# A change to a kernel

A Trainium2 kernel in raw Bass. Each change is traced through the code before it is run; then its result is given, and at the end why.

## The inputs

From the reference program:

~~~python
kernel_name = 'mk_adj_preln_d4_adj_r2_2b8be6'
~~~

The reference program's inputs, by name, type and shape:

~~~text
x: float32 [4096, 128]
adj: float32 [4096, 4096]
L0_gnn_gat_W: float32 [3, 128, 128]
L0_gnn_gat_a: float32 [3, 256, 1]
L0_gnn_edge_Wih: float32 [384, 128]
L0_gnn_edge_Whh: float32 [384, 128]
L0_gnn_edge_bih: float32 [384]
L0_gnn_edge_bhh: float32 [384]
L0_gnn_node_Wih: float32 [384, 128]
L0_gnn_node_Whh: float32 [384, 128]
L0_gnn_node_bih: float32 [384]
L0_gnn_node_bhh: float32 [384]
L1_gnn_weight: float32 [128, 128]
L1_gnn_bias: float32 [128]
L2_gnn_W: float32 [128, 128]
L2_gnn_attn_src: float32 [1, 128]
L2_gnn_attn_dst: float32 [1, 128]
L3_gnn_evals: float32 [4096]
L3_gnn_t: float32 [1]
~~~

## The kernel

This version passes the check below. Parts that the changes do not touch are left out, as marked.

~~~python
from contextlib import ExitStack, nullcontext
import concourse.bass as bass
from concourse import mybir
F32 = mybir.dt.float32
BF16 = mybir.dt.bfloat16
I32 = mybir.dt.int32
ALU = mybir.AluOpType
ACT = mybir.ActivationFunctionType
AX = mybir.AxisListType
P = 128
N = 4096
C = 128
T = N // P
CH = 512
Q = N // CH
B = CH // P
G = T // B
SLOT = B * CH
HALF = N // 2
HEADS = 3
N_LOADS = 18
STEPS = 2 * T
HRING = 5
FAR = 3e38
BIG = 1e30
FAR_UNIT = 2.0 ** 64
STEEP = 2.0 ** 126
# ... lines 28 to 35 left out
class Chain:
    def __init__(self, engine, sem):
        self.engine, self.sem, self.at, self.n = engine, sem, 0, 0
# ... lines 39 to 45 left out
    def enter(self, i, per):
        self.kept, self.per = self.at + self.n, per
        self.at, self.n = i * per + self.kept, 0
    def leave(self, times):
        assert self.n == self.per, (self.n, self.per)
        self.at, self.n = self.kept + times * self.per, 0
class Count:
    def __init__(self):
        self.at, self.n = 0, 0
# ... lines 55 to 57 left out
    def enter(self, i, per):
        self.kept, self.per = self.at + self.n, per
        self.at, self.n = i * per + self.kept, 0
    def leave(self, times):
        assert self.n == self.per, (self.n, self.per)
        self.at, self.n = self.kept + times * self.per, 0
def s_flat(s, i):
    return s[:, 3 * i:3 * i + 3, :].rearrange("p a t -> p (a t)")
def build(nc, x, adj, adjT, diag, gatW, gatWT, gata, wih, whh, bih, bhh, w1, bias1, w2, att_s, att_d,
          evals, t_in, ident_in, notI_in, sel_in, out):
    PASS_EDGES, PASS_MAX, PASS_HYP, PASS_GATMAX, PASS_SPEC, PASS_BACK = range(6)
    used = [8 * p + 8 * (p > PASS_MAX) for p in range(6)]
    ctx = ExitStack()
    with ctx:
# ... lines 72 to 76 left out
        arena = sb("arena", [P, 189 * 256])
        def at(kb, *dims, dt=F32):
            n = 1
            for d in dims:
                n *= d
            words = n if dt == F32 else n // 2
            start = int(kb * 256)
            v = arena[:, start:start + words]
            if dt != F32:
                v = v.bitcast(dt)
            if len(dims) == 1:
                return v
            names = "abcd"[:len(dims)]
            return v.rearrange(f"p ({' '.join(names)}) -> p {' '.join(names)}", **dict(zip(names, dims)))
        ring = [at(8 * s, SLOT) for s in range(G)]
        ring_all = at(0, G * SLOT)
        groups = [r.rearrange("p (b i) -> p b i", b=B) for r in ring]
        X = at(64, T, C)
        R = 80
# ... lines 96 to 104 left out
        V, VR = at(R + 90, T, 2 * HEADS), at(R + 91, T, 2 * HEADS)
# ... lines 106 to 108 left out
        sup_c = at(R + 107, CH)
        rows = at(R + 80, P)[0:HEADS * T, :]
        e_bc = at(R + 32, 2 * HEADS, HALF)
        no_edge, not_positive_edge = (at(R + 80 + 4 * i, HALF, dt=BF16) for i in range(2))
        signed_e = at(R + 88, HALF)
        logits = [at(R + 16, HALF), at(R + 24, HALF), at(R + 96, HALF)]
# ... lines 115 to 117 left out
        probs = [at(o, HALF) for o in probs_at]
        nm_at = ((R + 16, R + 24, R + 8), (40, 48, 56))
        nm_bc = [[at(o, HALF) for o in row] for row in nm_at]
        supT = at(R + 32, N)
        attT = [at(R + 8, HALF), at(R + 56, HALF)]
# ... lines 123 to 125 left out
        junk = at(R + 86, B, C)
        M1 = at(R + 32, T, C)
        TMP = at(R + 48, T, C)
        ACC = at(R + 64, T, C)
        chunk = at(R + 80, CH)
        src_bc = at(R + 16, N)
# ... lines 132 to 138 stand in the diff
        den_c = at(R + 106, CH)
        gat_p = [at(R + o, HALF) for o in (16, 24, 82, 90)]
        ident = sb("ident", [P, P])
        not_i = sb("not_i", [P, P], BF16)
        sel = sb("sel", [P, 8])
        wx = [sb(f"wih{i}", [P, 3 * C]) for i in range(2)]
# ... lines 145 to 153 left out
        dg = sb("dg", [P, T])
# ... lines 155 to 159 left out
        nmx = sb("nmx", [P, G * HEADS])
        nmf = sb("nmf", [P, 3, HEADS * T])
        s = sb("s", [P, 19, T])
        s4 = sb("s4", [P, 13, B])
        bn, mv = sb("bn", [P, B, 6]), sb("mv", [P, B, 2])
        ln = sb("ln", [P, 4, B])
        ones = sb("ones", [P, 1])
        sup_d = nc.dram_tensor("sup_d", (P, CH + N), F32, kind="Internal").ap()
# ... lines 168 to 173 stand in the diff
            squares_ready dve_chain signed_chain plain_chain edges_scaled blocks_cleared edge_cols_copied
            ln_var ln_sd h_ready tiles_turned turn_copied u_ready v_ready v_copied v19_ready masks_ready diagonal_ready
            support_copied support_stored edges_summed edges_ready edges_stored edge_cols_turned flag_ready
            e_broadcast logits_ready logits_used row_max_final den_scaled den_ready nm_turned nm_rows_ready
            nm_stored hw_ready hw_copied probs_ready probs_free heads_ready exponents_ready att_copied
# ... lines 179 to 186 stand in the diff
        loaded = [sem(f"tile_loaded{i}") for i in range(G)]
        gat_loaded = [sem(f"gat_loaded{i}") for i in range(G)]
        nm_loaded = [sem(f"nm_loaded{i}") for i in range(2)]
        heads_loaded = [sem(f"heads_loaded{i}") for i in range(HRING)]
        cells_loaded = [sem(f"cells_loaded{i}") for i in range(Q // 2)]
        x_loaded = [sem(f"x_loaded{i}") for i in range(4)]
        freed = [sem(f"tile_freed{i}") for i in range(G)]
        x_v = x.rearrange("(t p) c -> p t c", p=P)
        out_v = out.rearrange("(t p) c -> p t c", p=P)
        natural = adj.rearrange("(r p) j -> p r j", p=P)
        streams = {PASS_EDGES: adjT, PASS_HYP: adjT, PASS_SPEC: adj, PASS_BACK: adjT}
        def diagonal_blocks(slot):
            step = CH + P
            return arena[:, slot * SLOT:slot * SLOT + B * step].rearrange("p (b k) -> p b k", k=step)[:, :, 0:P]
        def settle(engine, name):
            engine.sem_inc(S[name], 1)
        block = ctx.enter_context(nc.Block())
        @block.sync
# ... lines 205 to 212 stand in the diff
                sp.dma_start(dst, src).then_inc(S["first_loaded"], 16)
            for g in range(G):
                sp.sem_inc(freed[g], 1)
            for p in range(6):
                if p == PASS_MAX:
                    v = adjT.rearrange("(t p) i -> p t i", p=P)
                    for half in range(2):
                        with sp.Fori(0, 4) as i:
                            for g in range(G):
                                n = used[p] + half * 8 + g // 4 + 1
                                for slot, dst, src in (
                                        (g % 4, ring[g % 4], natural[:, bass.ds(i * G + g, 1), half * HALF:(half + 1) * HALF]
                                         .rearrange("p r j -> p (r j)")),
                                        (4 + g % 4, groups[4 + g % 4], v[:, B * g:B * g + B, bass.ds(i * CH + half * 4 * CH, CH)])):
                                    sp.wait_ge(freed[slot], i * 2 + n)
                                    sp.dma_start(dst, src).then_inc(loaded[slot], 16)
                    for n in range(STEPS):
                        half, t, slot = n // T, n % T, n % HRING
                        if n < HRING:
                            sp.wait_ge(freed[slot], used[PASS_HYP] + 1)
                        else:
                            sp.wait_ge(S["heads_ready"], HEADS * (n - HRING + 1))
                        sp.dma_start(ring[slot], adjT[t * P:(t + 1) * P, half * HALF:(half + 1) * HALF])\
# ... lines 236 to 247 stand in the diff
                            sp.wait_ge(freed[slot], used[PASS_SPEC] + 1)
                        else:
                            sp.wait_ge(S["gat_w_ready"], n - G + 1)
                        sp.dma_start(ring[slot], adjT[t * P:(t + 1) * P, half * HALF:(half + 1) * HALF])\
                            .then_inc(gat_loaded[slot], 16)
                else:
                    v = streams[p].rearrange("(t p) i -> p t i", p=P)
                    if p == PASS_SPEC:
                        for g in range(G):
                            sp.wait_ge(S["gat_w_ready"], STEPS - G + g + 1)
                            sp.dma_start(groups[g], v[:, B * g:B * g + B, 0:CH]).then_inc(loaded[g], 16)
                    with sp.Fori(1 if p == PASS_SPEC else 0, Q) as q:
                        for g in range(G):
                            load(p, q, g, v[:, B * g:B * g + B, bass.ds(q * CH, CH)])
        @block.gpsimd
        def _(pool):
            pool.memset(ones[:], 1.0).then_inc(S["ones_ready"], 1)
            for name, n in (("logits_used", 3), ("probs_free", 4)):
                for _ in range(n):
                    pool.engine_nop().then_inc(S[name], 1)
            loads = [(sel[:], sel_in), (gw, gatW), (w1s[:], w1), (w2s[:], w2),
                     (avec[:, 0, :], bias1), (avec[:, 1, :], att_s), (avec[:, 2, :], att_d),
                     (dg[:], diag), (ev[:], evals), (tv[:], t_in)]
# ... lines 271 to 273 left out
            for dst, src in loads:
                pool.dma_start(dst, src).then_inc(S["const_loaded"], 16)
            pool.wait_ge(S["turn_copied"], G)
            pool.dma_start(hT_d, HT).then_inc(S["hT_stored"], 16)
# ... lines 278 to 283 left out
            def broadcast(first_row, half, place, signal):
                for h in range(HEADS):
                    pool.dma_start(e_bc[:, place * HEADS + h, :],
                                   e_d[first_row + h, half * HALF:(half + 1) * HALF].partition_broadcast(P))\
                        .then_inc(S[signal], 16)
            broadcast(0, 0, 0, "e_broadcast")
            with pool.If(any_negative):
                broadcast(HEADS, 0, 1, "second_broadcast")
            with pool.Else():
                broadcast(0, 1, 1, "second_broadcast")
            for half in range(2):
                if half:
                    with pool.If(any_negative):
                        pool.wait_ge(S["logits_ready"], 4 * G * HEADS)
# ... lines 298 to 309 stand in the diff
            pool.dma_start(nm_d, rows[:]).then_inc(S["nm_stored"], 16)
            pool.wait_ge(S["nm_stored"], 16)
            pool.wait_ge(S["logits_used"], 2 * T * HEADS + 3)
            nm_v = nm_d.rearrange("(h t) p -> h (t p)", h=HEADS)
            for half in range(2):
                for h in range(HEADS):
                    if half == 0 and h == HEADS - 1:
                        pool.wait_ge(S["hw_turned"], G)
                    if half == 1:
                        pool.wait_ge(freed[5 + h], used[PASS_HYP] + 1)
                    pool.dma_start(nm_bc[half][h], nm_v[h, half * HALF:(half + 1) * HALF].partition_broadcast(P))\
                        .then_inc(nm_loaded[half], 16)
            pool.wait_ge(S["probs_free"], HEADS * T + 4)
            pool.wait_ge(S["hT_stored"], 16)
# ... lines 324 to 326 left out
            pool.wait_ge(S["probs_free"], HEADS * STEPS + 4)
            pool.wait_ge(S["support_stored"], 16 * Q)
            for i in range(Q // 2):
                pool.dma_start(supT[:, pieces[i]], sup_d[:, CH + 2 * i * CH:CH + 2 * (i + 1) * CH]).then_inc(cells_loaded[i], 16)
# ... lines 331 to 337 left out
            for half, signal in enumerate(("src_broadcast", "src_second_broadcast")):
                pool.dma_start(src_bc[:, half * HALF:(half + 1) * HALF],
# ... lines 340 to 345 left out
            for piece, signal in ((slice(0, HALF), "first_dst_loaded"), (slice(HALF, N), "dst_loaded")):
                for h in range(2):
                    pool.dma_start(dst_all[h][:, piece], dst_v[h, piece].partition_broadcast(P)).then_inc(S[signal], 16)
            pool.memset(den_c, 0.0).then_inc(S["den_cleared"], 1)
            with pool.Fori(0, Q) as q:
                pool.wait_ge(S["ready_to_store"], q + 1)
                settle(pool, "pool_settled")
                pool.dma_start(out_v[:, bass.ds(q * B, B), :], X[:, bass.ds(q * B, B), :]).then_inc(S["out_stored"], 16)
            pool.wait_ge(S["out_stored"], 16 * Q)
        @block.tensor
        def _(pe):
            pe.wait_ge(S["first_loaded"], 64)
            pe.wait_ge(S["ones_ready"], 1)
            turned = [0]
            def turn(l):
                for k in range(G):
# ... lines 362 to 364 left out
                    for b in range(B):
                        last = pe.transpose(banks[turned[0] % 2][:, b * P:(b + 1) * P], H[:, B * k + b, :], ident[:])
# ... lines 367 to 378 left out
            def product(p, u, stationary, grows=None):
                def product_chunk(q, grows):
                    for g in range(G):
                        pe.wait_ge(loaded[g], q * 16 + 16 * (used[p] + 1))
                        if grows:
                            pe.wait_ge(grows[0], grows[1] + g + 1)
                        for b in range(B):
                            last = pe.matmul(banks[0][:], stationary[:, B * g + b, :], groups[g][:, b, :],
                                             start=(g == 0 and b == 0), stop=(g == G - 1 and b == B - 1))
                        last.then_inc(freed[g], 1)
# ... lines 389 to 391 left out
                with pe.Fori(1 if grows else 0, Q) as q:
# ... lines 393 to 414 left out
            with pe.Fori(0, Q) as q:
                for g in range(G):
# ... lines 417 to 423 left out
                    last.then_inc(freed[g], 1)
                pe.wait_ge(S["sums_copied"], q * 2 + 2)
            def add_parts(q, i):
                part = sums[:, bass.ds(q * CH, CH)]
                pe.matmul(banks[2 * i][0:4, :], sel[:, 0:4], part, start=True, stop=True)
                pe.matmul(banks[2 * i + 1][0:3, :], sel[:, 4:7], part, start=True, stop=True).then_inc(S["edges_summed"], 1)
# ... lines 430 to 443 left out
            pe.sem_inc(S["support_copied"], 1)
            for q in range(Q):
                pe.wait_ge(S["support_copied"], q + 1)
                for g in range(G):
                    pe.wait_ge(loaded[4 + g % 4], 16 * (used[PASS_MAX] + 2 * q + g // 4 + 1))
                    if g == q:
                        pe.wait_ge(S["diagonal_ready"], q + 1)
# ... lines 451 to 453 left out
                    last.then_inc(freed[4 + g % 4], 1)
            pe.wait_ge(S["den_ready"], 2)
            pe.transpose(banks[0][0:HEADS * T, 0:P], nmf[:, 2, :], ident[:]).then_inc(S["nm_turned"], 1)
            pe.wait_ge(S["support_copied"], Q + 1)
# ... lines 458 to 482 left out
            def gates(q, cell):
# ... lines 484 to 491 left out
                half, part = q // B, slice(q % B * CH, (q % B + 1) * CH)
# ... lines 493 to 525 left out
            def hyperbolic(q, first):
                if not first:
                    pe.wait_ge(S["chunk_evacuated"], q)
                for g in range(G):
# ... lines 530 to 535 left out
                    pe.wait_ge(loaded[g], q * 16 + 16 * (used[PASS_HYP] + 1))
# ... lines 537 to 539 left out
                    last.then_inc(freed[g], 1)
# ... lines 541 to 547 left out
            pe.transpose(banks[2][0:T, 0:P], s[:, 9, :], ident[:]).then_inc(S["gat_cols_turned"], 1)
# ... lines 549 to 561 left out
            def turn_denominators(half):
                pe.wait_ge(S["den_out"], half + 1)
                if half:
                    pe.wait_ge(S["acc_used"], half)
                for k in range(B):
                    last = pe.transpose(banks[4][:, k * P:(k + 1) * P], den_c[:, k * P:(k + 1) * P], ident[:])
                last.then_inc(S["den_turned"], 1)
            for n in range(STEPS):
# ... lines 570 to 575 left out
                pe.wait_ge(S["gat_w_ready"], n + 1)
# ... lines 577 to 582 left out
                for b in range(B):
                    last = pe.matmul(banks[den_banks[half]][32 * b:32 * b + 1, :], ones[:], buf[:, b * CH:(b + 1) * CH],
                                     start=first, stop=end)
                last.then_inc(S["gat_w_free"], 1)
# ... lines 587 to 593 left out
        def _(act):
# ... lines 595 to 601 left out
            def evacuate(q, p, u):
                act.wait_ge(freed[G - 1], q + (used[p] + 2))
# ... lines 604 to 616 left out
            with act.Fori(0, Q) as q:
                act.wait_ge(freed[G - 1], q + 2)
                act.activation(sums[0:VC, bass.ds(q * CH, CH)], banks[3][0:VC, :], ACT.Copy).then_inc(S["sums_copied"], 1)
                act.activation(sums[NEG0:NEG0 + VC, bass.ds(q * CH, CH)], banks[4][NEG0:NEG0 + VC, :], ACT.Copy)\
                    .then_inc(S["sums_copied"], 1)
            for q in range(Q):
# ... lines 623 to 625 left out
                act.activation(slope_p[q % 2][0:4, :], banks[2 * (q % 2)][0:4, :], ACT.Copy, scale=SLOPE)\
                    .then_inc(S["edges_sloped"], 1)
                act.activation(slope_m[q % 2][0:3, :], banks[2 * (q % 2) + 1][0:3, :], ACT.Copy, scale=SLOPE)\
# ... lines 629 to 640 left out
            row_tanh(s, 14, 14)
            for part in range(4):
                with act.Fori(0, 2) as i:
                    for g in range(G):
                        if g % 2 == 0:
                            slot = (g + 1) % 4
# ... lines 647 to 652 stand in the diff
                        for h in range(HEADS):
                            k = HEADS * g + h
                            act.wait_ge(S["logits_ready"], i * (G * HEADS) + (2 * part * G * HEADS + k + 1))
                            col = DEN.rearrange("p a n -> p (a n)")[:, bass.ds(i * (G * HEADS) + (2 * part * G * HEADS + k), 1)]
                            act.activation(logits[k % 3], logits[k % 3], ACT.Exp, bias=nmx[:, k:k + 1], scale=-1.0,
                                           accum_out=col).then_inc(S["logits_used"], 1)
                        if g in (1, 6):
                            with act.If(i) if part == 0 else nullcontext():
                                if g == 1:
                                    act.wait_ge(freed[G - 1], i * 2 + (used[PASS_MAX] + 4 * part + 1))
                                    act.activation(sup_c, banks[2][:], ACT.Copy).then_inc(S["support_copied"], 1)
                                else:
                                    act.wait_ge(S["support_stored"], i * 16 + 2 * part * 16)
                                    settle(act, "act_settled")
            act.wait_ge(freed[G - 1], used[PASS_HYP] + 1)
            act.activation(sup_c, banks[2][:], ACT.Copy).then_inc(S["support_copied"], 1)
            act.wait_ge(S["row_max_final"], 1)
            act.activation(s_flat(s, 0), s_flat(s, 0), ACT.Exp).then_inc(S["den_scaled"], 1)
            act.activation(s_flat(s, 1), s_flat(s, 1), ACT.Exp).then_inc(S["den_scaled"], 1)
            act.wait_ge(S["den_ready"], 1)
            act.activation(nmf[:, 1, :], nmf[:, 1, :], ACT.Ln).then_inc(S["den_scaled"], 1)
            act.wait_ge(S["nm_turned"], 1)
            act.activation(rows[:], banks[0][0:HEADS * T, 0:P], ACT.Copy).then_inc(S["nm_rows_ready"], 1)
            for t in range(T):
                act.wait_ge(S["hw_ready"], t + 1)
                act.activation(hW[:, t, :], banks[1 + t % 2][:, 0:HEADS * C], ACT.Copy).then_inc(S["hw_copied"], 1)
            act.wait_ge(S["flag_ready"], 1)
            signed = act.value_load(flag_i[NEG0:NEG0 + 1, 0:1], min_val=0, max_val=1)
            def copy_heads(half):
                act.wait_ge(S["probs_free"], HEADS * T * (half + 1) + 4)
                for b in range(B):
                    last = act.activation(attT[half][:, b * CH:(b + 1) * CH], banks[B * half + b][:], ACT.Copy, scale=1.0 / HEADS)
                last.then_inc(S["att_copied"], 1)
            for k in range(HEADS * STEPS):
# ... lines 687 to 692 left out
                else:
# ... lines 694 to 696 left out
                    act.activation(probs[k % 4], arena[:, bass.ds(signed * (own - plain) + plain, HALF)], ACT.Relu,
                                   bias=ecol[:, t, 7:8], scale=-1.0).then_inc(S["depths_ready"], 1)
                    act.wait_ge(S["depths_ready"], k // HEADS + 1)
                    act.activation(probs[k % 4], probs[k % 4], ACT.Exp, scale=-1.0).then_inc(S["probs_ready"], 1)
# ... lines 701 to 703 left out
            def scale_chunk(q):
# ... lines 705 to 707 left out
                for b in range(B):
                    last = act.activation(x_add[:, b * C:(b + 1) * C], banks[3][:, b * C:(b + 1) * C], ACT.Copy,
                                          scale=dg[:, B * q + b:B * q + b + 1])
                last.then_inc(S["gru_scaled"], 1)
            def relu_chunk(q):
                act.wait_ge(S["ln_factors"], q + 1)
                for b in range(B):
                    t = B * q + b
                    last = act.activation(H[:, t, :], X[:, t, :], ACT.Relu, bias=ln[:, 2, b:b + 1], scale=ln[:, 1, b:b + 1])
# ... lines 717 to 727 left out
            for q in range(Q):
                for cell in range(2):
# ... lines 730 to 733 left out
                    act.activation(gr[cell], bank[0][:], ACT.Tanh, bias=bsum[:, cell, 0:1], scale=0.5).then_inc(S["gate_r"], 1)
                    act.activation(gz[cell], bank[1][:], ACT.Tanh, bias=bsum[:, cell, 1:2], scale=0.5).then_inc(S["gate_z"], 1)
# ... lines 736 to 740 left out
                    act.activation(gn[cell], gt[cell], ACT.Tanh, bias=bi[:, cell, 2:3]).then_inc(S["gate_n"], 1)
# ... lines 742 to 769 left out
            with act.Fori(0, Q) as q:
                for c, per in ((roots, 2), (tanhs, 2), (logs, 1)):
                    c.enter(q, per)
# ... lines 773 to 779 left out
                root(2, q)
                act.wait_ge(S["tiles_turned"], q + (2 * G + 1))
                act.activation(hT4, banks[5][:], ACT.Copy).then_inc(S["turn_copied"], 1)
                act.wait_ge(S["mx_done"], q + (G + 1))
                act.activation(M2[:, bass.ds(q * B, B), :].rearrange("p b c -> p (b c)"), banks[6][:], ACT.Copy)\
                    .then_inc(S["mx_copied"], 1)
            for c in (roots, tanhs, logs):
# ... lines 787 to 804 stand in the diff
            act.wait_ge(S["first_dst_loaded"], 32)
            def slopes(n):
                half, t = n // T, n % T
                if n >= 4:
                    act.wait_ge(S["gat_w_free"], n - 3)
                if n == T:
                    act.wait_ge(S["dst_loaded"], 32)
                act.activation(gat_p[n % 4], dst_all[1][:, half * HALF:(half + 1) * HALF], ACT.Identity, scale=1.0,
                               bias=s[:, 8, t:t + 1]).then_inc(S["gat_slope_ready"], 1)
            def copy_out(half):
                act.wait_ge(S["gat_w_free"], T * (half + 1))
# ... lines 816 to 820 left out
            def copy_denominators(half):
                if half:
                    act.wait_ge(S["den_turned"], half)
                else:
                    act.wait_ge(S["den_cleared"], 1)
                for b in range(B):
                    last = act.activation(den_c[32 * b:32 * b + 1, :], banks[(4, 1)[half]][32 * b:32 * b + 1, :], ACT.Copy)
                last.then_inc(S["den_out"], 1)
# ... lines 829 to 832 left out
            def store_denominators(half):
                act.wait_ge(S["den_turned"], half + 1)
# ... lines 835 to 838 left out
            for n in range(STEPS):
                if n + 2 < STEPS:
                    slopes(n + 2)
                act.wait_ge(S["gat_logit_ready"], n + 1)
                act.activation(gat_p[n % 4], gat_p[n % 4], ACT.Exp).then_inc(S["gat_exp_ready"], 1)
# ... lines 844 to 856 left out
            with act.Fori(0, Q // 2) as qq:
                for q in (qq * 2, qq * 2 + 1):
                    act.wait_ge(S["exp_in"], q + 1)
                    flat = TMP[:, bass.ds(q * B, B), :].rearrange("p b c -> p (b c)")
                    act.activation(flat, flat, ACT.Exp).then_inc(S["exp_out"], 1)
            with act.Fori(0, Q // 2) as qq:
                for q in (qq * 2, qq * 2 + 1):
                    root(3, q)
                    act.wait_ge(S["ln_factors"], q + (Q + 1))
                    for b in range(B):
                        x_row, h_row = (a[:, bass.ds(q * B + b, 1), :].rearrange("p b c -> p (b c)") for a in (X, H))
                        last = act.activation(h_row, x_row, ACT.Relu, bias=ln[:, 2, b:b + 1], scale=ln[:, 1, b:b + 1])
                    last.then_inc(S["h_ready"], 1)
                    act.wait_ge(S["h_ready"], q + (3 * G + 1))
            act.wait_ge(S["exp_in"], Q + 1)
            act.activation(s[:, 7, :], s[:, 7, :], ACT.Exp).then_inc(S["exp_out"], 1)
            act.wait_ge(S["exp_out"], Q + 1)
            with act.Fori(0, Q) as q:
                evacuate(q, PASS_SPEC, 2)
                for b in range(B):
                    last = act.activation(M1[:, bass.ds(q * B + b, 1), :].rearrange("p b c -> p (b c)"),
                                          banks[1][:, b * C:(b + 1) * C], ACT.Copy,
                                          scale=s[:, 7, :][:, bass.ds(q * B + b, 1)])
                last.then_inc(S["chunk_stored"], 1)
            with act.Fori(0, Q) as q:
                evacuate(q, PASS_BACK, 3)
                act.wait_ge(S["ready_to_store"], q + 1)
                settle(act, "act_settled")
        @block.vector
        def _(dve):
# ... lines 887 to 889 left out
            def sc(i):
                return s[:, i, :]
            def ts(o, a, s1, s2, op0, op1=ALU.bypass):
                ch(v.tensor_scalar(o, a, s1, s2, op0, op1) if s2 is not None else v.tensor_scalar(o, a, s1, None, op0))
            def tt(o, a, b_, op):
                ch(v.tensor_tensor(o, a, b_, op))
# ... lines 896 to 936 left out
            for part in range(3):
                src = V if part == 0 else VR
                dst = V19[:, :, 1 + 6 * part:7 + 6 * part]
# ... lines 940 to 942 left out
                else:
                    v.tensor_copy(dst, src).then_inc(S["v19_ready"], 1)
            dve.wait_ge(S["first_loaded"], 64)
            for q in range(Q):
                for g in range(G):
                    dve.wait_ge(loaded[g], q * 16 + 16)
                    if q == g:
                        d = diagonal_blocks(g)
                        ch(v.tensor_tensor(d, d, not_i[:].unsqueeze(1).broadcast_to([P, B, P]), ALU.mult))
                    if g >= 2:
                        dve.wait_ge(freed[g - 2], q + 2)
                    else:
                        dve.wait_ge(freed[g + 6], q + 1)
                    v.tensor_scalar(mask_pos[g % 2], groups[g], 0.0, None, ALU.is_gt).then_inc(S["masks_ready"], 1)
                    v.tensor_scalar(mask_neg[g % 2], groups[g], 0.0, None, ALU.is_lt)\
                        .then_inc(S["masks_ready"], 1)
            dve.wait_ge(S["const_loaded"], 16 * N_LOADS)
            dve.wait_ge(freed[G - 1], Q + 1)
# ... lines 961 to 982 left out
            ts(flag[at_count, :], flag[at_count, :], 1.0, None, ALU.min)
# ... lines 984 to 993 left out
            def artanh(s_, a, o):
                x_, x2, lg, se = (s_[:, i, :] for i in (9, 10, 11, 12))
                ts(x_, s_[:, a, :], CLIP, None, ALU.min)
                ts(lg, x_, -1.0, 1.0, ALU.mult, ALU.add)
# ... lines 998 to 1001 left out
                ts(se, x2, 1.0 / 17, None, ALU.mult)
# ... lines 1003 to 1005 left out
                ts(x2, x_, 0.25, None, ALU.is_lt)
                tt(se, se, x2, ALU.mult)
                ts(x2, x_, 0.25, 0.5, ALU.is_ge, ALU.mult)
# ... lines 1009 to 1015 left out
            ts(bsum[:], bsum[:], 0.5, None, ALU.mult)
# ... lines 1017 to 1019 left out
            ts(sc(13), sc(13), TINY, None, ALU.max)
            tanhed(v.tensor_copy(sc(14), sc(13)))
            ts(sc(14), sc(14), MAXNORM, None, ALU.min)
# ... lines 1023 to 1026 left out
            dve.wait_ge(S["hT_stored"], 16)
            dve.wait_ge(S["logits_used"], 3)
            def maxima_part(part, link, signed):
                half, on_diagonal = part // 2, part in (0, 3)
                if part % 2 == 0 and signed:
                    dve.wait_ge(S["e_broadcast"], 16 * HEADS * (half + 1))
                    dve.wait_ge(S["second_broadcast"], 16 * HEADS * (half + 1))
# ... lines 1034 to 1040 stand in the diff
                            dve.wait_ge(loaded[k % 4], i * 32 + 16 * (used[PASS_MAX] + 4 * part + k // 4 + 1))
                            if on_diagonal:
                                settle(dve, "dve_settled")
                                d = ring_all[:, bass.ds(i * (G * P) + (k % 4 * SLOT + k * P), P)]
                                v.tensor_tensor(d, d, not_i[:], ALU.mult).then_inc(S["blocks_cleared"], 1)
                        if on_diagonal:
                            dve.wait_ge(S["blocks_cleared"], i * G + (2 * G * half + g + 1))
                        if g % 2:
# ... lines 1049 to 1055 stand in the diff
                            if signed:
                                if h:
                                    dve.wait_ge(S["logits_ready"], i * (G * HEADS) + (2 * part * G * HEADS + k))
                                link(v.scalar_tensor_tensor(signed_e, half_rows, 0.0, e_bc[:, HEADS + h, :],
                                                            ALU.is_lt, ALU.mult))
                                link(v.tensor_tensor(signed_e, signed_e, e_row, ALU.add))
                                e_row = signed_e
                            dve.wait_ge(S["logits_used"], i * (G * HEADS) + (2 * part * G * HEADS + k + 1))
                            settle(dve, "dve_settled")
                            v.tensor_tensor_reduce(logits[k % 3], mask, e_row, FAR_UNIT, FAR,
                                                   ALU.add, ALU.min, nmx[:, k:k + 1]).then_inc(S["logits_ready"], 1)
                        dve.wait_ge(S["logits_ready"], i * (G * HEADS) + (2 * part * G * HEADS + HEADS * g + HEADS))
                        v.sem_inc(freed[g % 4], 1)
                    col = NM.rearrange("p a n -> p (a n)")[:, bass.ds(i * (G * HEADS) + 2 * part * G * HEADS, G * HEADS)]
                    link(v.tensor_copy(col, nmx[:]))
                link.leave(2)
            with dve.If(any_negative):
                for part in range(4):
                    maxima_part(part, signed_chain, True)
            with dve.Else():
                for part in range(4):
                    maxima_part(part, plain_chain, False)
# ... lines 1078 to 1100 left out
            ts(ecol[:, :, 7], ecol[:, :, HEADS - 1], -1.0, None, ALU.mult)
            def begin_tile(n, link):
                half, t, tile = n // T, n % T, ring[n % HRING]
# ... lines 1104 to 1106 left out
                if t // (T // 2) == half:
                    d = tile[:, t % (T // 2) * P:(t % (T // 2) + 1) * P]
                    link(v.tensor_tensor(d, d, not_i[:], ALU.mult))
            def exponents(k, link, signed):
                n, h = k // HEADS, k % HEADS
                half, t, buf, last = n // T, n % T, probs[k % 4], h == HEADS - 1
                if h == 0:
                    begin_tile(n, link)
                if last and not signed:
                    return
                dve.wait_ge(S["probs_free"], k + 1)
                if signed:
                    link(v.tensor_scalar(buf, ring[n % HRING], 0.0, ecol[:, t, 4 + h:5 + h], ALU.is_lt, ALU.mult))
# ... lines 1120 to 1123 left out
                    link(shifted)
                v.tensor_scalar(buf, buf if signed else nm_bc[half][h], ecol[:, t, h:h + 1], 0.0, ALU.add, ALU.min)\
                    .then_inc(S["exponents_ready"], 1)
            def heads_pass(link, signed):
                if not signed:
                    v.sem_inc(S["last_exponents_ready"], STEPS)
                for k in range(2):
                    exponents(k, link, signed)
                for k in range(HEADS * STEPS):
                    dve.wait_ge(S["probs_ready"], k + 1)
                    v.tensor_tensor(probs[k % 4], probs[k % 4], ring[k // HEADS % HRING], ALU.mult)\
                        .then_inc(S["heads_ready"], 1)
                    if k + 2 < HEADS * STEPS:
                        exponents(k + 2, link, signed)
            with dve.If(any_negative):
# ... lines 1139 to 1174 left out
            for k in range(G):
                tiles = slice(B * k, B * k + B)
                dve.wait_ge(S["mx_copied"], k + 1)
                tt(TMP[:, tiles, :], M1[:, tiles, :], avec[:, 3, :].unsqueeze(1).broadcast_to([P, B, C]), ALU.mult)
# ... lines 1179 to 1182 left out
            ts(sc(4), sc(4), TINY, None, ALU.max)
            ts(sc(6), sc(6), TINY, None, ALU.max)
# ... lines 1185 to 1187 left out
            ts(sc(8), sc(8), MAXNORM, None, ALU.min)
            over(s, 7, 8, 6)
            tt(sc(9), sc(17), sc(7), ALU.mult)
            ts(sc(9), sc(9), 2.0, 1.0, ALU.mult, ALU.add)
            tt(sc(10), sc(8), sc(8), ALU.mult)
            ts(sc(11), sc(9), y2, None, ALU.add)
            tt(sc(11), sc(11), sc(7), ALU.mult)
            ts(sc(13), sc(10), y2, None, ALU.mult)
            tt(sc(13), sc(13), sc(9), ALU.add)
            ts(sc(13), sc(13), TINY, None, ALU.max)
            ts(sc(10), sc(10), -1.0, 1.0, ALU.mult, ALU.add)
# ... lines 1199 to 1208 left out
            ts(sc(4), sc(4), TINY, None, ALU.max)
            ts(sc(5), sc(4), MAXNORM, None, ALU.min)
# ... lines 1211 to 1214 left out
            for g in range(G):
                tiles = slice(B * g, B * g + B)
                def factor(i):
                    return sc(i)[:, tiles].unsqueeze(2).broadcast_to([P, B, C])
                ch.also(v.tensor_tensor(M1[:, tiles, :], M1[:, tiles, :], factor(14), ALU.mult))
                tt(TMP[:, tiles, :], avec[:, 3, :].unsqueeze(1).broadcast_to([P, B, C]), factor(15), ALU.mult)
# ... lines 1221 to 1224 left out
            def wide4(col):
                return col.unsqueeze(2).broadcast_to([P, B, C])
            with dve.Fori(0, Q) as q:
                ch.enter(q, LINKS_3)
                for c, per in ((roots, 2), (tanhs, 2), (logs, 1)):
                    c.enter(q, per)
                dve.wait_ge(S["chunk_stored"], q + 1)
                squares(c4(3), acc4, tmp4)
                ts(acc4, acc4, 0.0, None, ALU.max)
                squares(c4(5), acc4, tmp4)
                ts(c4(4), c4(4), TINY, None, ALU.max)
                tanhed(v.tensor_copy(c4(8), c4(4)))
                ts(c4(8), c4(8), MAXNORM, TINY, ALU.min, ALU.max)
# ... lines 1238 to 1240 left out
                ts(c4(5), c4(5), TINY, None, ALU.max)
                tanhed(v.tensor_copy(c4(8), c4(5)))
                ts(c4(8), c4(8), MAXNORM, None, ALU.min)
# ... lines 1244 to 1246 left out
                x4 = X[:, bass.ds(q * B, B), :]
# ... lines 1248 to 1251 left out
                m4 = M2[:, bass.ds(q * B, B), :]
                for i in range(2):
                    tt(tmp4, m4, avec[:, 1 + i, :].unsqueeze(1).broadcast_to([P, B, C]), ALU.mult)
                    ch(v.tensor_reduce(s[:, i, :][:, bass.ds(q * B, B)], tmp4, AX.X, ALU.add))
            ch.leave(Q)
            for c in (roots, tanhs, logs):
# ... lines 1258 to 1278 stand in the diff
            ts(sc(3), dg[:], 0.0, None, ALU.is_gt)
            tt(sc(3), sc(3), ecol[:, :, 3], ALU.add)
            ts(sc(3), sc(3), float(N) - 0.5, -BIG, ALU.is_gt, ALU.mult)
            tt(sc(2), sc(2), sc(3), ALU.max)
            tt(sc(4), sc(1), sc(2), ALU.subtract)
            ts(sc(5), sc(1), SLOPE, None, ALU.mult)
            v.tensor_tensor(sc(5), sc(5), sc(2), ALU.subtract).then_inc(S["gat_max_done"], 1)
            dve.wait_ge(S["first_dst_loaded"], 32)
            def scores(n):
                half, t, buf = n // T, n % T, gat_p[n % 4]
                if n == T:
                    dve.wait_ge(S["dst_loaded"], 32)
                dve.wait_ge(S["gat_slope_ready"], n + 1)
                v.scalar_tensor_tensor(buf, dst_all[0][:, half * HALF:(half + 1) * HALF], s[:, 0, t:t + 1], buf,
                                       ALU.add, ALU.max).then_inc(S["gat_logit_ready"], 1)
            scores(0)
            for n in range(STEPS):
                if n + 1 < STEPS:
                    scores(n + 1)
                dve.wait_ge(gat_loaded[n % G], 16 * (n // G + 1))
                dve.wait_ge(S["gat_exp_ready"], n + 1)
                v.scalar_tensor_tensor(gat_p[n % 4], ring[n % G], 0.0, gat_p[n % 4], ALU.is_gt, ALU.min)\
                    .then_inc(S["gat_w_ready"], 1)
            with dve.Fori(0, Q // 2) as qq:
                ch.enter(qq, 8)
                for q in (qq * 2, qq * 2 + 1):
                    tiles = bass.ds(q * B, B)
                    dve.wait_ge(S["chunk_stored"], q + (Q + 1))
                    dve.wait_ge(S["acc_used"], 2)
                    ts(c4(6), sc(6)[:, tiles], 1e-8, None, ALU.add)
                    ch(v.reciprocal(c4(6), c4(6)))
                    tt(ACC[:, tiles, :], ACC[:, tiles, :], wide4(c4(6)), ALU.mult)
                    v.tensor_scalar(TMP[:, tiles, :], ACC[:, tiles, :], 0.0, None, ALU.min).then_inc(S["exp_in"], 1)
                    ch(v.scalar_tensor_tensor(X[:, tiles, :], ACC[:, tiles, :], 0.0, X[:, tiles, :], ALU.max, ALU.add))
            ch.leave(Q // 2)
            with dve.Fori(0, Q // 2) as qq:
                ch.enter(qq, 2 * LINKS_5)
                for q in (qq * 2, qq * 2 + 1):
                    tiles = bass.ds(q * B, B)
                    dve.wait_ge(S["exp_out"], q + 1)
# ... lines 1319 to 1321 left out
            ch.leave(Q // 2)
            ts(tv[:], tv[:], 1e-8, -1.0, ALU.max, ALU.mult)
            v.tensor_scalar(sc(7), ev[:], tv[:, 0:1], None, ALU.mult).then_inc(S["exp_in"], 1)
            with dve.Fori(0, Q) as q:
                dve.wait_ge(S["chunk_turned"], q + (3 * Q + 1))
                settle(dve, "dve_settled")
                x4 = X[:, bass.ds(q * B, B), :]
                v.tensor_tensor(x4, x4, banks[1][:].rearrange("p (b c) -> p b c", b=B), ALU.add).then_inc(S["ready_to_store"], 1)
def kernel(**inputs):
# ... lines 1331 to 1337 left out
    def row(a):
        return np.ascontiguousarray(np.broadcast_to(a.reshape(1, C), (P, C)))
    not_i = np.ones((P, 15 * P), ml_dtypes.bfloat16)
    not_i[:, 7 * P:8 * P] = 1 - np.eye(P)
    sel = np.zeros((P, 8), np.float32)
    sel[0, 3] = 1
    for part in range(3):
        for h in range(HEADS):
            a1, a2 = 1 + 6 * part + 2 * h, 2 + 6 * part + 2 * h
# ... lines 1347 to 1349 left out
    arrays = {
# ... lines 1351 to 1361 left out
        "evals": cols(f["L3_gnn_evals"], T), "t_in": np.ascontiguousarray(np.broadcast_to(f["L3_gnn_t"].reshape(1, 1), (P, 1))),
        "ident": np.eye(P, dtype=np.float32), "not_i": not_i, "sel": sel,
# ... lines 1364 to 1370 left out
~~~

## The check

Each version is built for the chip and then run in the instruction-level simulator with its race detector on. The run must end, and the outputs must be finite and agree with the reference within bounds. A version can fail by a data race, a semaphore race, a deadlock, NaN or inf, wrong values, a read of memory that it has not written, or a refusal by the build. The simulator fills memory that was never written with NaN and refuses most reads of bytes that still belong to an earlier tile.

## Change 1, to the kernel above

~~~diff
--- before.py
+++ after.py
@@ -132,7 +132,7 @@
         M2 = at(R, T, C)
         acc4, tmp4, h4 = (at(R + 48 + 2 * i, B, C) for i in range(3))
         hT4 = at(R + 54, CH)
-        not_positive = [at(R + 82 + 4 * i, HALF, dt=BF16) for i in range(2)]
+        not_positive = [at(8 * slot, HALF, dt=BF16) for slot in range(G)]
         masked_src = at(R + 90, HALF)
         dst_all = [at(R + 48, N), at(R + 32, N)]
         out_c = at(R + 98, HALF)
@@ -168,6 +168,7 @@
         hT_d = nc.dram_tensor("hT_d", (P, N), F32, kind="Internal").ap()
         e_d = nc.dram_tensor("e_d", (2 * HEADS, N), F32, kind="Internal").ap()
         nm_d = nc.dram_tensor("nm_d", (HEADS * T, P), F32, kind="Internal").ap()
+        mask_d = nc.dram_tensor("mask_d", (STEPS, P, HALF), BF16, kind="Internal").ap()
         gat_d = nc.dram_tensor("gat_d", (3 * T, P), F32, kind="Internal").ap()
         names = """const_loaded edges_sloped src_second_broadcast hw_turned hw_turn_copied sums_copied
              first_dst_loaded first_loaded second_broadcast x_added gru_scaled ln_factors
@@ -179,8 +180,8 @@
             gates_done gate_r gate_z gate_n_in gate_n gru_out gru_turned mx_done mx_copied norms_ready
             norms_rooted tanh_in tanh_out log_in log_out tangent_ready chunk_evacuated chunk_turned
             chunk_stored acc_used gat_cols_turned gat_rows_ready gat_rows_stored src_broadcast gat_max_done
-            dst_loaded den_cleared gat_slope_ready gat_logit_ready gat_exp_ready gat_w_ready gat_w_free signs_ready
-            signs_used den_out den_turned exp_in exp_out ready_to_store out_stored ones_ready hT_stored
+            dst_loaded den_cleared gat_slope_ready gat_logit_ready gat_exp_ready gat_w_ready gat_w_free even_mask_ready
+            even_mask_stored odd_mask_stored den_out den_turned exp_in exp_out ready_to_store out_stored ones_ready hT_stored
             last_exponents_ready depths_ready no_edge_ready sums_cleared
             pool_settled pe_settled act_settled dve_settled""".split()
         S = {n: sem(n) for n in names}
@@ -205,8 +206,7 @@
         def _(sp):
             def load(p, i, g, src):
                 sp.wait_ge(freed[g], i + (used[p] + 1))
-                dst = ring[g] if p == PASS_GATMAX else groups[g]
-                sp.dma_start(dst, src).then_inc(loaded[g], 16)
+                sp.dma_start(groups[g], src).then_inc(loaded[g], 16)
             for k in range(4):
                 sp.dma_start(X[:, G * k:G * k + G, :], x_v[:, G * k:G * k + G, :]).then_inc(x_loaded[k], 16)
             for dst, src in ((ident[:], ident_in), (gwT, gatWT), (ga[:], gata), (not_i[:], notI_in[:, 7 * P:8 * P])):
@@ -236,12 +236,11 @@
                             .then_inc(heads_loaded[slot], 16)
                     sp.wait_ge(S["heads_ready"], HEADS * STEPS)
                 elif p == PASS_GATMAX:
-                    for half in range(2):
-                        with sp.Fori(0, 4) as i:
-                            for g in range(G):
-                                load(p, i + 4 * half, g,
-                                     natural[:, bass.ds(i * G + g, 1), half * HALF:(half + 1) * HALF]
-                                     .rearrange("p r j -> p (r j)"))
+                    sp.wait_ge(S["even_mask_stored"], 16 * (STEPS // 2))
+                    sp.wait_ge(S["odd_mask_stored"], 16 * (STEPS // 2))
+                    for n in range(STEPS):
+                        sp.wait_ge(freed[n % G], n // G + used[p] + 1)
+                        sp.dma_start(not_positive[n % G], mask_d[n]).then_inc(loaded[n % G], 16)
                     for n in range(STEPS):
                         half, t, slot = n // T, n % T, n % G
                         if n < G:
@@ -298,12 +297,22 @@
                         broadcast(0, 1, 0, "e_broadcast")
                         broadcast(HEADS, 1, 1, "second_broadcast")
                 for q in range(B * half, B * half + B):
-                    pool.wait_ge(loaded[4 + q % 4], 16 * (used[PASS_MAX] + 2 * q + q // 4 + 1))
-                    d = diagonal_blocks(4 + q % 4)
-                    pool.tensor_tensor(d, d, not_i[:].unsqueeze(1).broadcast_to([P, B, P]), ALU.mult).then_inc(S["diagonal_ready"], 1)
-                    if q:
-                        pool.wait_ge(S["support_copied"], q + 1)
-                        pool.dma_start(sup_d[:, q * CH:(q + 1) * CH], sup_c).then_inc(S["support_stored"], 16)
+                    for g in range(G):
+                        if g == q:
+                            pool.wait_ge(loaded[4 + q % 4], 16 * (used[PASS_MAX] + 2 * q + q // 4 + 1))
+                            d = diagonal_blocks(4 + q % 4)
+                            pool.tensor_tensor(d, d, not_i[:].unsqueeze(1).broadcast_to([P, B, P]), ALU.mult)\
+                                .then_inc(S["diagonal_ready"], 1)
+                        n = G * q + g
+                        if g % 2:
+                            pool.wait_ge(S["no_edge_ready"], n // 2 + 1)
+                            pool.dma_start(mask_d[n], not_positive_edge).then_inc(S["odd_mask_stored"], 16)
+                        else:
+                            pool.wait_ge(S["even_mask_ready"], n // 2 + 1)
+                            pool.dma_start(mask_d[n], no_edge).then_inc(S["even_mask_stored"], 16)
+                        if g == 2 and q:
+                            pool.wait_ge(S["support_copied"], q + 1)
+                            pool.dma_start(sup_d[:, q * CH:(q + 1) * CH], sup_c).then_inc(S["support_stored"], 16)
             pool.wait_ge(S["support_copied"], Q + 1)
             pool.dma_start(sup_d[:, Q * CH:], sup_c).then_inc(S["support_stored"], 16)
             pool.wait_ge(S["nm_rows_ready"], 1)
@@ -647,6 +656,8 @@
                             act.wait_ge(loaded[slot], i * 32 + 16 * (used[PASS_MAX] + 4 * part + (g + 1) // 4 + 1))
                             if part in (0, 3):
                                 act.wait_ge(S["blocks_cleared"], i * G + (2 * G * (part // 3) + g + 2))
+                            with act.If(i) if part == 0 and g == 0 else nullcontext():
+                                act.wait_ge(S["odd_mask_stored"], i * 64 + (128 * part + 8 * g))
                             settle(act, "act_settled")
                             act.activation(not_positive_edge, ring[slot], ACT.Relu, bias=ones[:], scale=-STEEP)\
                                 .then_inc(S["no_edge_ready"], 1)
@@ -787,18 +798,6 @@
                 c.leave(Q)
             act.wait_ge(S["gat_cols_turned"], 2)
             act.activation(rows[0:T, :], banks[2][0:T, 0:P], ACT.Copy).then_inc(S["gat_rows_ready"], 1)
-            for _ in range(2):
-                act.sem_inc(S["signs_used"], 1)
-            for half in range(2):
-                with act.Fori(0, 4) as i:
-                    for g in range(G):
-                        act.wait_ge(loaded[g], i * 16 + 16 * (used[PASS_GATMAX] + 4 * half + 1))
-                        act.wait_ge(S["signs_used"], i * G + (4 * G * half + g + 1))
-                        settle(act, "act_settled")
-                        act.activation(not_positive[g % 2], ring[g], ACT.Relu, bias=ones[:], scale=-STEEP)\
-                            .then_inc(S["signs_ready"], 1)
-                        act.wait_ge(S["signs_ready"], i * G + (4 * G * half + g + 1))
-                        act.sem_inc(freed[g], 1)
             act.wait_ge(S["gat_cols_turned"], 3)
             act.wait_ge(S["gat_rows_stored"], 16)
             act.activation(rows[0:2 * T, :], banks[2][0:2 * T, 0:P], ACT.Copy).then_inc(S["gat_rows_ready"], 1)
@@ -1034,7 +1033,7 @@
                 elif part % 2 == 0:
                     dve.wait_ge(S["second_broadcast" if half else "e_broadcast"], 16 * HEADS)
                 with dve.Fori(0, 2) as i:
-                    link.enter(i, (G + 2 * G * HEADS if signed else G // 2) + 1)
+                    link.enter(i, (G // 2 + G + 2 * G * HEADS if signed else G // 2) + 1)
                     for g in range(G):
                         half_rows = ring[g % 4]
                         for k in (g, g + 1) if g % 2 == 0 else ():
@@ -1049,7 +1048,17 @@
                             dve.wait_ge(S["no_edge_ready"], i * (G // 2) + (G * part + (g + 1) // 2))
                         mask = not_positive_edge if g % 2 and not signed else no_edge
                         if mask is no_edge:
-                            link(v.tensor_scalar(no_edge, half_rows, 0.0, None, ALU.is_equal))
+                            if g % 2 == 0:
+                                with dve.If(i) if part == 0 and g == 0 else nullcontext():
+                                    dve.wait_ge(S["even_mask_stored"], i * 64 + (128 * part + 8 * g))
+                                settle(dve, "dve_settled")
+                                link(v.tensor_scalar(no_edge, half_rows, 0.0, None, ALU.is_le))
+                                v.sem_inc(S["even_mask_ready"], 1)
+                            if signed:
+                                if g % 2 == 0:
+                                    dve.wait_ge(S["even_mask_stored"], i * 64 + (128 * part + 8 * g + 16))
+                                    settle(dve, "dve_settled")
+                                link(v.tensor_scalar(no_edge, half_rows, 0.0, None, ALU.is_equal))
                         for h in range(HEADS):
                             k = HEADS * g + h
                             e_row = e_bc[:, h if signed else half * HEADS + h, :]
@@ -1258,21 +1267,21 @@
                 c.leave(Q)
             ts(sc(9), sc(0), -NEAR_UNIT, None, ALU.mult)
             v.tensor_scalar(sc(8), sc(0), SLOPE, None, ALU.mult).then_inc(S["gat_cols_turned"], 1)
+            ts(sc(3), dg[:], 0.0, -1.0, ALU.is_gt, ALU.mult)
             dve.wait_ge(S["src_broadcast"], 16)
             for half in range(2):
                 if half:
                     dve.wait_ge(S["src_second_broadcast"], 16)
-                with dve.Fori(0, 4) as i:
-                    ch.enter(i, G + 1)
-                    for g in range(G):
-                        dve.wait_ge(S["signs_ready"], i * G + (4 * G * half + g + 1))
-                        settle(dve, "dve_settled")
-                        ch(v.tensor_tensor_reduce(masked_src, not_positive[g % 2], src_bc[:, half * HALF:(half + 1) * HALF],
-                                                  FAR_UNIT, FAR, ALU.add, ALU.min, nmx[:, g:g + 1]))
-                        v.sem_inc(S["signs_used"], 1)
-                    ch(v.tensor_copy(s[:, 2 + half, :][:, bass.ds(i * G, G)], nmx[:, 0:G]))
-                ch.leave(4)
-            tt(sc(2), sc(2), sc(3), ALU.min)
+                for t in range(T):
+                    g = t % G
+                    dve.wait_ge(loaded[g], 16 * (used[PASS_GATMAX] + B * half + t // G + 1))
+                    if t // (T // 2) == half:
+                        d = not_positive[g][:, t % (T // 2) * P:(t % (T // 2) + 1) * P]
+                        ch(v.scalar_tensor_tensor(d, ident[:], sc(3)[:, t:t + 1], d, ALU.mult, ALU.add))
+                    v.tensor_tensor_reduce(masked_src, not_positive[g], src_bc[:, half * HALF:(half + 1) * HALF],
+                                           FAR_UNIT, FAR, ALU.add, ALU.min, sc(4 + half)[:, t:t + 1]).then_inc(freed[g], 1)
+                    dve.wait_ge(freed[g], used[PASS_GATMAX] + B * half + t // G + 2)
+            tt(sc(2), sc(4), sc(5), ALU.min)
             tt(sc(2), sc(1), sc(2), ALU.subtract)
             ts(sc(3), sc(2), SLOPE, None, ALU.mult)
             tt(sc(2), sc(2), sc(3), ALU.max)
~~~

### Trace

1. Hunks, in order.
- `not_positive` moves from two bf16 tiles at R+82/R+86 to eight 4 KiB tiles at the starts of the ring slots.
- `mask_d` is a new internal DRAM tensor (64, 128, 2048) in bf16.
- `signs_ready`/`signs_used` go; `even_mask_ready`, `even_mask_stored` and `odd_mask_stored` arrive.
- `load` always targets `groups[g]`.
- SP's GATMAX pass reads `mask_d[n]` instead of adj.
- Pool's support loop gains 64 mask stores, and the support store moves to g == 2.
- ACT waits on `odd_mask_stored` before it writes `not_positive_edge`.
- ACT's sign loop is removed.
- The link count of `maxima_part` changes for signed.
- DVE builds `no_edge` with `is_le`, signals it, and for signed rebuilds it with `is_equal`.
- DVE's GATMAX loop is unrolled with a diagonal fix and writes sc(4)/sc(5).

2. Link counts. Plain: even g gives one link each, 4, plus the final copy: `G // 2 + 1` = 5. Signed: 4 `is_le`, 8 `is_equal`, 2·8·3 = 48, plus 1. The formula gives 4+8+48+1 = 61. They agree with the assert in `leave`.

3. Mask numbering. Pool uses n = 8q+g. The producers run part, i, g, so q = 2·part+i and n = 16·part+8i+g. With half = part//2 and t = 16·(part%2)+8i+g, n = 32·half+t, which is what SP and DVE's GATMAX read. Pool waits `even_mask_ready` at n//2+1: n=0 wants 1, n=30 wants 16, n=62 wants 32. Odd n=1 wants `no_edge_ready` 1, n=63 wants 32. All agree.

4. Guards on rewriting. DVE waits `even_mask_stored` ≥ 64i+128·part+8g before an even mask. For part 0, i=0, g=2 that is 16, one store. For part 1, i=0, g=0 it is 128, eight stores. For part 3, i=1, g=6 it is 64+384+48 = 496, 31 stores. ACT's odd form has the same arithmetic. Only one DMA per semaphore is in flight, so the Trainium skill's DMA warning about two in-flight DMAs sharing a semaphore does not bite. The signed `is_equal` waits for +16, which protects the current store.

5. Can Pool's new order deadlock? Pool at q meets the diagonal at g == q, after masks 8q..8q+q-1. PE needs `diagonal_ready` only at its own piece q, so it frees pieces below q without it. SP's natural load for g needs support slots freed only from pieces up to g-5, plus DVE's g-4. For q=7, masks 56..62 need natural tiles 0..7, and support piece 6 needs PE's piece 2 freed, which follows `support_copied` 8 from ACT at g == 1. Pool's g == 2 wait for `support_copied` q+1 is met by that same ACT step, which needs only masks 0 and 1 of the iteration. ACT's g == 6 wait for `support_stored` 16q follows Pool's g == 2 store. Pool's signed wait for `logits_ready` 96 at half 1 comes after the stores of q = 0..3. No cycle is visible.

6. GATMAX counts. used[PASS_GATMAX] = 24+8 = 32. SP waits freed at n//8+33; n=0 gives 33, n=63 gives 40. DVE frees by the reduce and waits 32+4·half+t//8+2: first 34, last 41. The next pass asks used[PASS_SPEC]+1 = 41. `loaded` gains eight per slot, as the old pass gave. These meet.

7. Values. The PASS_MAX tiles have their diagonal cleared for parts 0 and 3, so the stored mask holds 1 there. DVE adds ident·sc(3), with sc(3) = -(dg>0), where `t // (T // 2) == half`, which is exactly parts 0 and 3. That gives 0 for a positive diagonal. Even masks are 1 for x ≤ 0; odd masks keep the Relu form the old GAT pass used. `ts(sc(3), ...)` precedes; sc(4) and sc(5) are fully written, columns 0..31, before the `min`.

8. Operands. `no_edge` and `mask_d[n]` are both bf16, so no cast. The diagonal fix has two SBUF inputs starting at partition 0, and a [P,1] scalar. Legal by the skill's rules. Each `mask_d[n]` is written once; SP waits 16·32 on both stored semaphores before its first load.

9. Who overwrites the source tiles after the last stores? `no_edge` spans R+80 to R+84, read by Pool's DMA of n = 62. `rows = at(R + 80, P)[0:HEADS * T, :]` is 0.5 KiB at the same R+80, on partitions 0..95. ACT writes it by `act.activation(rows[:], banks[0][0:HEADS * T, 0:P], ACT.Copy)` after `nm_turned`. Question: does that write follow the completion of DMA n = 62?

10. The completion raises `even_mask_stored` to 512. Its waiters: DVE in `maxima_part`, and SP before the GATMAX loads. On the plain branch DVE's highest value is 496, taken before mask 62 exists; the +16 wait stands under `if signed`. SP's wait comes after `heads_ready` of all heads, which is far later than `rows`. ACT's last waits before it are `row_max_final`, `den_ready` and `nm_turned`; PE's transpose waits `den_ready` 2. These descend from DVE having read `no_edge`, not from the DMA having read it. `diagonal_ready` 8 shows that Pool issued n = 62, not that it finished. The DMA page says a later DMA's completion would not order it either, and ACT's last `support_stored` wait, 112, covers a store issued before n = 62. Lines 1078 to 1100 are left out, but they are unchanged and the semaphore is new to this diff, so they cannot wait on it.

11. The earlier version had no DMA reading this tile; DVE's own completion was enough. Now the write to `rows` and the DMA read of the same bytes are unordered on the plain branch. On the signed branch the 512 wait orders tile 62. For n = 63 in R+84 to R+88, `odd_mask_stored` 512 is likewise awaited only by SP at GATMAX; ACT's last wait is 496. The next writers there may be `probs`, whose places are left out.

12. Weighing: counts, deadlock and values close. What remains is the tail of the mask stores: the DMA of `mask_d[62]` out of `no_edge` against ACT's write of `rows`. It is certain to be unordered on the plain branch; which branch the inputs take is not printed, though nonnegative adjacency is likely. In time the DMA probably finishes first, so wrong values are less likely than a report by the race detector. Forecast: a data race.

Verdict before the run: it fails with a data race (chance of passing: 27 in 100).

### Result

The version failed with a data race.

~~~text
RaceCondition: Single-core race (core 0)
WRITE(arena) without proper synchronization with prior op READ(arena) that updates even_mask_stored to 512, but this WRITE only waited on even_mask_stored >= 496. The prior op is SDMA packets on SWDGE queue 0 (qPoolDynamic) engines 0,1,2,3,4,5,6,7,8,9,10,11,12,13,14,15 (#96 on engine 0).
Prior Instruction I-1188 :  PL DMACopy wait:S[even_mask_ready]>=32 out=[dt.bfloat16@mask_d_set+16252928:[[2048, 128], [1, 2048]]] in=[dt.bfloat16@arena_set+81920:[[96768, 128], [1, 2048]]] queue=qPoolDynamic mode=Copy oob_is_err=True cce_op=AluOpType.bypass single_packet=False ant_dge_precooked=False  update:S[even_mask_stored]+=16
Current Instruction I-5500 : ACT Activation wait:S[nm_turned]>=1 out=[dt.float32@arena_set+40960:[[48384, 96], [1, 128]]] in=[dt.float32@bank0_set:[[512, 96], [1, 128]], 0, 1, 0] func=ActivationFunctionType.Copy  update:S[nm_rows_ready]++1
~~~

## Trying a fix

Steps 9 and 10 found it: I-1188 is the store of `mask_d[62]` raising `even_mask_stored` to 512; I-5500 writes `rows`, ordered only after 496. DVE should await both final stores once maxima end; this likely covers later writers of `not_positive_edge`'s bytes too.

~~~diff
--- before.py
+++ after.py
@@ -1085,4 +1085,6 @@
                 for part in range(4):
                     maxima_part(part, plain_chain, False)
+            dve.wait_ge(S["even_mask_stored"], 16 * (STEPS // 2))
+            dve.wait_ge(S["odd_mask_stored"], 16 * (STEPS // 2))
             rt = "p (t h) -> p h t"
             by_head = nmf[:].rearrange("p a (h t) -> p a h t", h=HEADS)
~~~

Both waits ask 16 * 32 = 512, the final totals. DVE's later signals, likely including `den_ready`, carry that order through PE's `nm_turned` to the write of `rows`. Pool's last stores need only masks, pieces and `support_copied`, none of which follows DVE's new waits, so no cycle appears. No link count changes. What remains is a fault in the new GATMAX loop that this race hid; its counts of `loaded` and `freed` close, so passing is likely. Chance of passing: 82 in 100.

The patched version passed the check.

The pass confirms that DVE's progress carries the stores' completion to the write of `rows`, as the forecast guessed for left-out lines; it does not prove the odd wait, which no run tested alone, and the patched version was not run on a chip. It cures the fault, giving up any overlap of DVE's next work with the last stores. Another place for the even wait is in ACT, before the activation into `rows[:]`; it is aimed at the reported pair alone.

## Why change 1 failed

The rule that decides it comes from the Trainium skill's DMA page: only the full completion count shows that a DMA has finished. Before the change no DMA read `no_edge`, so DVE's own progress protected those bytes. A chip has the same missing order: a late store could send `rows` bytes into columns 0 to 255 of mask 62 on 96 partitions. How likely that is in time was not run.

The trace in hindsight. Steps 9 and 10 decided it before the run. Recounted and holding: 61 links in step 2, the last guard of step 4, 112 for `support_stored` in step 10, and the `freed` values 33 to 41 in step 6.

The result settles step 12's doubt about the branch: the signed branch would have waited for the full count, so the unsigned one ran. It leaves open the odd tile of step 11, whose next writers the printed lines do not settle; the patched version awaits `odd_mask_stored` 512 as well. Step 10's account of `row_max_final` and `den_ready` rested on left-out lines, and step 12's view that the DMA probably finishes first was a guess. Step 10 is too broad where it says that a later DMA's completion would not order the store: what has to be ordered here is the store's read, and within one ring, that is one queue of one engine, a later packet's write comes after an earlier packet's read. Across engines nothing is ordered. The finding stands, because no printed wait before the write of `rows` covers a store issued after `mask_d[62]`.

To carry over. When a change adds a DMA that reads a scratch tile in a loop, check the last store: the loop's guard waits only for the one before it, so the next writer of any tile at those bytes, under whatever name, needs to be ordered after the last store's read, which a wait for the final completion count gives.
